# Reordering the attend stage's per-half pipeline across VectorE, TensorE and ScalarE, with a bf16 path for the running maxima

A Trainium2 kernel in raw Bass, reviewed for correctness before it was run.

## The reference

~~~python
import numpy as np
import jax
import jax.numpy as jnp
def _softmax(x, axis=-1):
    return jax.nn.softmax(x, axis=axis)
def _gelu(x):
    return jax.nn.gelu(x, approximate=True)
def _silu(x):
    return jax.nn.silu(x)
def _sigmoid(x):
    return jax.nn.sigmoid(x)
def _layernorm(x, axis=-1, eps=1e-05):
    m = jnp.mean(x, axis=axis, keepdims=True)
    v = jnp.var(x, axis=axis, keepdims=True)
    return (x - m) / jnp.sqrt(v + eps)
def _scatter_add(tgt, idx, src, axis=0):
    return tgt.at[idx].add(src)
def _segment_sum(src, seg, n):
    return jax.ops.segment_sum(src, seg, n)
kernel_name = 'mk_gnn_resnorm_d2_gnn_r8_72dfe0'
def setup_inputs(seed: int=0):
    np.random.seed(seed)
    _w = jnp.asarray
    def _rec_inputs():
        import jax
        import jax.numpy as jnp
        _gk = jax.random.key(seed)
        x = -0.000202 + 1 * jax.random.normal(jax.random.fold_in(_gk, 1), (6250, 128), jnp.float32)
        src = jax.random.randint(jax.random.fold_in(_gk, 2), (100000,), 0, 6250, jnp.int32)
        dst = jnp.minimum((6250 * jax.random.uniform(jax.random.fold_in(_gk, 3), (100000,)) ** 2.0).astype(jnp.int32), 49999)
        _o = jnp.argsort(dst, stable=True)
        src = src[_o]
        dst = dst[_o]
        edge_attr_128 = -6.47781e-05 + 0.999943 * jax.random.normal(jax.random.fold_in(_gk, 11), (100000, 128), jnp.float32)
        edge_weight = 0.000614103 + 0.999867 * jax.random.normal(jax.random.fold_in(_gk, 13), (100000,), jnp.float32)
        return (x, src, dst, edge_attr_128, edge_weight)
    x, src, dst, edge_attr_128, edge_weight = _rec_inputs()
    def _L0_gnn_setup():
        import jax, jax.numpy as jnp
        import numpy as np
        N_NODES = 6250
        key = jax.random.key(seed)
        ks = jax.random.split(key, 8)
        x = jax.random.normal(ks[0], (N_NODES, 128), dtype=jnp.float32)
        edge_attr = jax.random.normal(ks[1], (200000, 128), dtype=jnp.float32)
        u = jax.random.normal(ks[2], (1, 16), dtype=jnp.float32)
        d_in = 128 + 128 + 16
        W1 = jax.random.normal(ks[3], (d_in, 1024), dtype=jnp.float32) * (1.0 / np.sqrt(d_in))
        b1 = jnp.zeros((1024,), dtype=jnp.float32)
        W2 = jax.random.normal(ks[4], (1024, 128), dtype=jnp.float32) * (1.0 / np.sqrt(1024))
        b2 = jnp.zeros((128,), dtype=jnp.float32)
        edge_index = jax.random.randint(ks[5], (2, 200000), 0, N_NODES, dtype=jnp.int64)
        return {'x': x, 'edge_attr': edge_attr, 'u': u, 'W1': W1, 'b1': b1, 'W2': W2, 'b2': b2, 'edge_index': edge_index}
    _L0_gnn_all = _L0_gnn_setup()
    _L0_gnn_in = {k: v for k, v in _L0_gnn_all.items() if k in ('u', 'W1', 'b1', 'W2', 'b2')}
    del _L0_gnn_all
    def _L1_gnn_setup():
        import jax, jax.numpy as jnp
        import numpy as np
        N, F, H, C = (6250, 128, 4, 32)
        E = 100000
        D = H * C
        def _tconv(x, src, dst, ea, Wq, bq, Wk, bk, Wv, bv, We, Ws, bs):
            n = x.shape[0]
            q = (x @ Wq + bq).reshape(n, H, C)
            k = (x @ Wk + bk).reshape(n, H, C)
            v = (x @ Wv + bv).reshape(n, H, C)
            e = (ea @ We).reshape(-1, H, C)
            kj = k[src] + e
            alpha = jnp.einsum('ehc,ehc->eh', q[dst], kj) / jnp.sqrt(jnp.float32(C))
            amax = jax.ops.segment_max(alpha, dst, num_segments=n)
            ex = jnp.exp(alpha - amax[dst])
            denom = jax.ops.segment_sum(ex, dst, num_segments=n)
            w = ex / (denom[dst] + 1e-16)
            msg = (v[src] + e) * w[:, :, None]
            out = jax.ops.segment_sum(msg, dst, num_segments=n).reshape(n, D)
            return out + x @ Ws + bs
        key = jax.random.key(seed)
        ks = jax.random.split(key, 24)
        s = lambda i, shape, scale: jax.random.normal(ks[i], shape, dtype=jnp.float32) * scale
        inp = {'x': s(0, (N, F), 1.0), 'edge_index': jax.random.randint(ks[1], (2, E), 0, N), 'edge_attr': s(2, (E,), 1.0), 'Wq1': s(3, (F, D), 1.0 / np.sqrt(F)), 'bq1': jnp.zeros((D,), jnp.float32), 'Wk1': s(4, (F, D), 1.0 / np.sqrt(F)), 'bk1': jnp.zeros((D,), jnp.float32), 'Wv1': s(5, (F, D), 1.0 / np.sqrt(F)), 'bv1': jnp.zeros((D,), jnp.float32), 'We1': s(6, (1, D), 1.0), 'Ws1': s(7, (F, D), 1.0 / np.sqrt(F)), 'bs1': jnp.zeros((D,), jnp.float32), 'Wq2': s(8, (D, D), 1.0 / np.sqrt(D)), 'bq2': jnp.zeros((D,), jnp.float32), 'Wk2': s(9, (D, D), 1.0 / np.sqrt(D)), 'bk2': jnp.zeros((D,), jnp.float32), 'Wv2': s(10, (D, D), 1.0 / np.sqrt(D)), 'bv2': jnp.zeros((D,), jnp.float32), 'We2': s(11, (1, D), 1.0), 'Ws2': s(12, (D, D), 1.0 / np.sqrt(D)), 'bs2': jnp.zeros((D,), jnp.float32)}
        return inp
    _L1_gnn_all = _L1_gnn_setup()
    _L1_gnn_in = {k: v for k, v in _L1_gnn_all.items() if k in ('Wq1', 'bq1', 'Wk1', 'bk1', 'Wv1', 'bv1', 'We1', 'Ws1', 'bs1', 'Wq2', 'bq2', 'Wk2', 'bk2', 'Wv2', 'bv2', 'We2', 'Ws2', 'bs2')}
    del _L1_gnn_all
    return {'x': x, 'src': src, 'dst': dst, 'edge_attr_128': edge_attr_128, 'edge_weight': edge_weight, 'L0_gnn_u': _L0_gnn_in['u'], 'L0_gnn_W1': _L0_gnn_in['W1'], 'L0_gnn_b1': _L0_gnn_in['b1'], 'L0_gnn_W2': _L0_gnn_in['W2'], 'L0_gnn_b2': _L0_gnn_in['b2'], 'L1_gnn_Wq1': _L1_gnn_in['Wq1'], 'L1_gnn_bq1': _L1_gnn_in['bq1'], 'L1_gnn_Wk1': _L1_gnn_in['Wk1'], 'L1_gnn_bk1': _L1_gnn_in['bk1'], 'L1_gnn_Wv1': _L1_gnn_in['Wv1'], 'L1_gnn_bv1': _L1_gnn_in['bv1'], 'L1_gnn_We1': _L1_gnn_in['We1'], 'L1_gnn_Ws1': _L1_gnn_in['Ws1'], 'L1_gnn_bs1': _L1_gnn_in['bs1'], 'L1_gnn_Wq2': _L1_gnn_in['Wq2'], 'L1_gnn_bq2': _L1_gnn_in['bq2'], 'L1_gnn_Wk2': _L1_gnn_in['Wk2'], 'L1_gnn_bk2': _L1_gnn_in['bk2'], 'L1_gnn_Wv2': _L1_gnn_in['Wv2'], 'L1_gnn_bv2': _L1_gnn_in['bv2'], 'L1_gnn_We2': _L1_gnn_in['We2'], 'L1_gnn_Ws2': _L1_gnn_in['Ws2'], 'L1_gnn_bs2': _L1_gnn_in['bs2']}
def reference(x, src, dst, edge_attr_128, edge_weight, L0_gnn_u, L0_gnn_W1, L0_gnn_b1, L0_gnn_W2, L0_gnn_b2, L1_gnn_Wq1, L1_gnn_bq1, L1_gnn_Wk1, L1_gnn_bk1, L1_gnn_Wv1, L1_gnn_bv1, L1_gnn_We1, L1_gnn_Ws1, L1_gnn_bs1, L1_gnn_Wq2, L1_gnn_bq2, L1_gnn_Wk2, L1_gnn_bk2, L1_gnn_Wv2, L1_gnn_bv2, L1_gnn_We2, L1_gnn_Ws2, L1_gnn_bs2):
    import jax
    import jax.numpy as jnp
    def _L0_gnn_ref(x, edge_attr, u, W1, b1, W2, b2, edge_index):
        import jax, jax.numpy as jnp
        import numpy as np
        N_NODES = 6250
        n = x.shape[0]
        recv_idx = edge_index[1]
        recv_agg = jax.ops.segment_sum(edge_attr, recv_idx, num_segments=n)
        u_b = jnp.broadcast_to(u, (n, u.shape[-1]))
        collected = jnp.concatenate([recv_agg, x, u_b], axis=-1)
        h = jax.nn.relu(collected @ W1 + b1)
        updated_nodes = h @ W2 + b2
        return updated_nodes
    def _L1_gnn_ref(x, edge_index, edge_attr, Wq1, bq1, Wk1, bk1, Wv1, bv1, We1, Ws1, bs1, Wq2, bq2, Wk2, bk2, Wv2, bv2, We2, Ws2, bs2):
        import jax, jax.numpy as jnp
        import numpy as np
        N, F, H, C = (6250, 128, 4, 32)
        E = 100000
        D = H * C
        def _tconv(x, src, dst, ea, Wq, bq, Wk, bk, Wv, bv, We, Ws, bs):
            n = x.shape[0]
            q = (x @ Wq + bq).reshape(n, H, C)
            k = (x @ Wk + bk).reshape(n, H, C)
            v = (x @ Wv + bv).reshape(n, H, C)
            e = (ea @ We).reshape(-1, H, C)
            kj = k[src] + e
            alpha = jnp.einsum('ehc,ehc->eh', q[dst], kj) / jnp.sqrt(jnp.float32(C))
            amax = jax.ops.segment_max(alpha, dst, num_segments=n)
            ex = jnp.exp(alpha - amax[dst])
            denom = jax.ops.segment_sum(ex, dst, num_segments=n)
            w = ex / (denom[dst] + 1e-16)
            msg = (v[src] + e) * w[:, :, None]
            out = jax.ops.segment_sum(msg, dst, num_segments=n).reshape(n, D)
            return out + x @ Ws + bs
        src, dst = (edge_index[0], edge_index[1])
        ea = edge_attr.reshape(-1, 1)
        h = _tconv(x, src, dst, ea, Wq1, bq1, Wk1, bk1, Wv1, bv1, We1, Ws1, bs1)
        h = jax.nn.relu(h)
        h = _tconv(h, src, dst, ea, Wq2, bq2, Wk2, bk2, Wv2, bv2, We2, Ws2, bs2)
        return jax.nn.relu(h)
    edge_index = jnp.stack([src, dst])
    x = _layernorm(x + _L0_gnn_ref(x, edge_attr_128, L0_gnn_u, L0_gnn_W1, L0_gnn_b1, L0_gnn_W2, L0_gnn_b2, edge_index), axis=-1)
    x = _layernorm(x + _L1_gnn_ref(x, edge_index, edge_weight, L1_gnn_Wq1, L1_gnn_bq1, L1_gnn_Wk1, L1_gnn_bk1, L1_gnn_Wv1, L1_gnn_bv1, L1_gnn_We1, L1_gnn_Ws1, L1_gnn_bs1, L1_gnn_Wq2, L1_gnn_bq2, L1_gnn_Wk2, L1_gnn_bk2, L1_gnn_Wv2, L1_gnn_bv2, L1_gnn_We2, L1_gnn_Ws2, L1_gnn_bs2), axis=-1)
    return x
_drawn_inputs = setup_inputs
def setup_inputs(seed=0):
    import zlib
    import numpy as np
    out = dict(_drawn_inputs(seed))
    spreads = {'L0_gnn_b1': (0.0, 0.1),
     'L0_gnn_b2': (0.0, 0.1),
     'L1_gnn_bq1': (0.0, 0.335),
     'L1_gnn_bk1': (0.0, 0.8),
     'L1_gnn_bv1': (0.0, 0.1),
     'L1_gnn_bs1': (0.0, 0.1),
     'L1_gnn_bq2': (0.0, 0.1),
     'L1_gnn_bk2': (0.0, 0.8),
     'L1_gnn_bv2': (0.0, 0.1),
     'L1_gnn_bs2': (0.0, 0.1)}
    factors = {}
    for name, (base, spread) in spreads.items():
        noise = np.random.default_rng([zlib.crc32(name.encode()), seed]).standard_normal(out[name].shape)
        drawn = base * np.exp(spread * noise) if base else spread * noise
        out[name] = jnp.asarray(drawn.astype(out[name].dtype))
    for name, factor in factors.items():
        out[name] = (out[name] * factor).astype(out[name].dtype)
    return out
~~~

## The kernel before

This version passed the check below.

Parts that the change does not touch are left out, as marked.

~~~python
from contextlib import ExitStack
import concourse.bass as bass
import concourse.mybir as mybir
import numpy as np
F32 = mybir.dt.float32
BF16 = mybir.dt.bfloat16
I32 = mybir.dt.int32
ALU = mybir.AluOpType
ACT = mybir.ActivationFunctionType
AX = mybir.AxisListType
P = 128
NODES, EDGES, FEAT, HEADS = 6250, 100000, 128, 4
HC = FEAT // HEADS
GLOB, HID = 16, 1024
NW = -(-NODES // P)
ROWS = NW * P
NT = -(-EDGES // P)
BODY = 4
HALF = BODY // 2
MIN_BODIES = 2
TABLE = NT + MIN_BODIES * BODY + 2
TB = -(-NT // P)
NCH = HID // P
SLOTS = 4
QW = FEAT + HEADS
HP = HC + 2
PW = HEADS * HP
OUTW = 7
OUT_OF = (-(-OUTW // 2), OUTW // 2)
BIG = float(2 ** 100)
SCALE = float(HC) ** -0.5
EPS = 1e-5
PACK = 1024
SUM_OF_COUNTS = "the bounds stage makes them so"
MAXB = NW * (-(-(NT + 1) // BODY)) + NW * MIN_BODIES
# ... lines 36 to 39 left out
def build(nc, x, x_t, src_t, dst_t, dst_r, ew_t, edge_attr, u_t, w1, b1_t, w2, b2,
          wcat1, bcat1, we1, wcat2, bcat2, we2, out):
    kv = [nc.dram_tensor(f"kv{n}", [ROWS, 2 * FEAT], F32).ap() for n in (1, 2)]
    ctx = ExitStack()
    with ctx:
        def sb(name, shape, dt=F32):
            return ctx.enter_context(nc.sbuf_tensor(name, shape, dt))
        def pb(name, shape, dt=F32):
            return ctx.enter_context(nc.psum_tensor(name, shape, dt))
        def sem(name):
            return ctx.enter_context(nc.semaphore(name))
# ... lines 51 to 70 left out
        ring = sb("ring", [P, SLOTS, BODY, 2 * FEAT])
        epst = sb("epst", [P, 1])
        stats_done = sem("stats_done")
        bank = [pb(f"bank{n}", [P, 512]) for n in range(8)]
        def tile_of(i, w_row, eng):
            first_body, first_tile = w_row
            return nc.s_assert_within(
                first_tile + (i - first_body) * BODY, 0, TABLE - BODY,
                skip_runtime_bounds_check_because="the bodies of a window end at most two bodies past its last tile")
        def window(eng, w):
            return unpack(eng, 0, w)
        def after(eng, w):
            return unpack(eng, 1, w)
        def unpack(eng, row, w):
            both = eng.value_load(tab[0:1, row, bass.ds(w, 1)], min_val=0, max_val=PACK * MAXB + NT)
            a = nc.s_assert_within(eng.snap(both // PACK), 0, MAXB, skip_runtime_bounds_check_because=SUM_OF_COUNTS)
            t = nc.s_assert_within(eng.snap(both % PACK), 0, NT, skip_runtime_bounds_check_because=SUM_OF_COUNTS)
# ... lines 88 to 95 left out
def bounds_stage(nc, ctx, m):
    (src_sb, dst_sb, dst_i, ew_sb, tab, wbase, iota_n, ident, identb, ones, sel, q_all, x1, wcat, bcat,
     web, bank, s_all, epst) = (m[k] for k in (
        "src_sb", "dst_sb", "dst_i", "ew_sb", "tab", "wbase", "iota_n", "ident", "identb", "ones", "sel",
        "q_all", "x1", "wcat", "bcat", "web", "bank", "s_all", "epst"))
    W1 = NW + 1
    FAR = 1024.0
    with ExitStack() as c:
        def sb(name, shape, dt=F32):
            return c.enter_context(nc.sbuf_tensor(name, shape, dt))
# ... lines 106 to 114 left out
        reach_c = sb("reach_c", [2 * W1, 1])
        row = sb("row", [1, 2 * W1])
        first = sb("first", [1, W1 + 1])
        count = sb("count", [1, W1])
# ... lines 119 to 121 left out
        loaded = c.enter_context(nc.semaphore("b_loaded"))
        made = c.enter_context(nc.semaphore("b_made"))
        steps = c.enter_context(nc.semaphore("b_steps"))
        turned = c.enter_context(nc.semaphore("b_turned"))
# ... lines 126 to 128 left out
        def _(pool):
# ... lines 130 to 144 left out
            pool.memset(q_all[:, NW, :], 0.0).then_inc(made, 1)
            pool.memset(epst[:, :], EPS).then_inc(made, 1)
            pool.memset(m["zerob"][:, :], 0.0).then_inc(made, 1)
            pool.wait_ge(made, 11)
# ... lines 149 to 164 left out
        def _(dve):
# ... lines 166 to 189 left out
            step(dve.tensor_reduce(reach[:, 1, :], above[:, :, :].rearrange("p b w -> p w b"), AX.X, ALU.max))
            dve.wait_ge(turned, 1)
            step(dve.tensor_reduce(reach_c[:, :], bank[0][0:2 * W1, 0:P], AX.X, ALU.max))
            blank[0] = n[0]
            dve.wait_ge(turned, 2)
            step(dve.tensor_copy(row[:, :], bank[1][0:1, 0:2 * W1]))
            step(dve.tensor_scalar(first[:, 0:W1], row[:, W1:2 * W1], -1.0, FAR, ALU.mult, ALU.add))
            step(dve.tensor_scalar(first[:, 0:W1], first[:, 0:W1], float(NT - 1), None, ALU.min))
            step(dve.tensor_tensor(count[:, :], row[:, 0:W1], first[:, 0:W1], ALU.subtract))
            step(dve.tensor_scalar(count[:, :], count[:, :], float(BODY - 1), float(MIN_BODIES * BODY),
                                   ALU.add, ALU.max))
# ... lines 201 to 213 left out
        def _(pe):
            pe.wait_ge(made, 11)
            pe.wait_ge(steps, blank[0] - 1)
            pe.transpose(bank[0][0:2 * W1, 0:P], reach[:, :, :].rearrange("p a w -> p (a w)"),
                         ident[:, :]).then_inc(turned, 1)
            pe.wait_ge(steps, blank[0])
            pe.matmul(bank[1][0:1, 0:2 * W1], reach_c[:, :], ident[0:2 * W1, 0:2 * W1],
                      start=True, stop=True).then_inc(turned, 1)
def branch4(eng, i, emit):
    k = eng.snap(i % SLOTS)
# ... lines 224 to 233 left out
def fill_ring(eng, m, windows, lag, start, landed, per_body, ready):
    window, tile_of = m["window"], m["tile_of"]
    def tell(at):
        def wait(k):
            eng.wait_ge(landed[k], (at // SLOTS) * per_body)
            eng.sem_inc(ready, 1)
        branch4(eng, at, wait)
    def one(i, row):
        t = eng.snap(tile_of(i, row, eng))
        branch4(eng, i, lambda k: start(k, i, t))
        tell(i + SLOTS - lag)
# ... lines 245 to 251 left out
def in_halves(eng, m, first, step, end):
    window = m["window"]
    first((0, 0, (0, window(eng, 0)[1])))
    with eng.Fori(0, NW) as w:
        a, t0 = window(eng, w)
        last, t1 = m["after"](eng, w)
        b = last + 1
        row = (a, t0)
        with eng.Fori(a, last) as i:
            step(0, (i, w, row), (i, w, row), (i + 1, w, row))
            step(1, (i, w, row), (i + 1, w, row), (i + 1, w, row))
        i = last
        ahead = (b, w + 1, (b, t1))
        step(0, (i, w, row), (i, w, row), ahead)
        step(1, (i, w, row), ahead, ahead)
        end(w, 2 * b)
def make_onehot(dve, m, out, s, now):
    i, w, row = now
    t = m["tile_of"](i, row, dve)
    return dve.scalar_tensor_tensor(
        out[:, :, :], repeat(m["iota_n"][:, :].unsqueeze(1), 1, HALF), m["wbase"][:, bass.ds(w, 1)],
        repeat(m["dst_sb"][:, bass.ds(t + HALF * s, HALF)].unsqueeze(2), 2, P), ALU.add, ALU.is_equal)
def collect_stage(nc, m):
    agg_all, ring, bank = (m[k] for k in ("agg_all", "ring", "bank"))
    edge_rows = m["edge_attr"].rearrange("(t p) f -> p t f", p=P)
    LAG = 2
    with ExitStack() as c:
        onehot = [c.enter_context(nc.sbuf_tensor(f"c_onehot{s}", [P, HALF, P], F32)) for s in (0, 1)]
        landed = [c.enter_context(nc.semaphore(f"c_landed{k}")) for k in range(SLOTS)]
        rows_ready, freed, hot, summed, closed, kept = (
            c.enter_context(nc.semaphore(n)) for n in
# ... lines 283 to 285 left out
        def _(sp):
# ... lines 287 to 289 left out
            sp.sem_inc(freed, SLOTS)
            total, _, _, tell = fill_ring(sp, m, NW, LAG, load, landed, 16, rows_ready)
            for back in range(LAG, 0, -1):
                tell(total + SLOTS - back)
        @block.vector
        def _(dve):
            def first(now):
                for s in (0, 1):
                    make_onehot(dve, m, onehot[s], s, now).then_inc(hot, 1)
            def step(s, now, near, far):
                dve.wait_ge(summed, 2 * now[0] + s + 1)
                make_onehot(dve, m, onehot[s], s, far).then_inc(hot, 1)
                if s == 1:
                    dve.sem_inc(freed, 1)
# ... lines 304 to 309 left out
        def _(pe):
            def zero(start):
                return pe.matmul(bank[0][:, 0:FEAT], m["zerob"][:, :], m["zerob"][:, :], start=start, stop=not start,
                                 skip_group_check=True)
            with pe.Fori(0, NW) as w:
                a, _ = m["window"](pe, w)
                b, _ = m["window"](pe, w + 1)
                pe.wait_ge(kept, w)
                zero(True)
                with pe.Fori(a, b) as i:
                    for s in (0, 1):
                        if s == 0:
                            pe.wait_ge(rows_ready, i + 1 + LAG)
                        pe.wait_ge(hot, 2 * i + s + 1)
                        for k in range(HALF):
                            rows = ring[:, bass.ds(i % SLOTS, 1), HALF * s + k, 0:FEAT].rearrange("p a f -> p (a f)")
                            last = pe.matmul(bank[0][:, 0:FEAT], onehot[s][:, k, :], rows,
                                             start=False, stop=False, skip_group_check=True)
                        last.then_inc(summed, 1)
                zero(False).then_inc(closed, 1)
def store_projections(dve, chain, m, layer, w, proj, kv_out, prod):
    q_all, s_all, bcat, web = m["q_all"], m["s_all"], m["bcat"][layer], m["web"][layer]
    here = bass.ds(w, 1)
    chain(dve.tensor_tensor(kv_out[:, :], proj[:, FEAT:3 * FEAT], bcat[:, FEAT:3 * FEAT], ALU.add))
    chain(dve.scalar_tensor_tensor(q_all[:, here, 0:FEAT].rearrange("p a f -> p (a f)"), proj[:, 0:FEAT], SCALE,
                                   bcat[:, 0:FEAT], ALU.mult, ALU.add), wait=True)
    chain(dve.tensor_tensor(s_all[:, here, :].rearrange("p a f -> p (a f)"), proj[:, 3 * FEAT:4 * FEAT],
                            bcat[:, 3 * FEAT:4 * FEAT], ALU.add))
    chain(dve.tensor_tensor(prod, q_all[:, here, 0:FEAT].rearrange("p a f -> p (a f)"), web[:, :], ALU.mult), wait=True)
    chain(dve.tensor_reduce(q_all[:, here, FEAT:QW].rearrange("p a h -> p (a h)"),
                            prod.rearrange("p (h c) -> p h c", h=HEADS), AX.X, ALU.add), wait=True)
class Chain:
    def __init__(self, eng, sem, per, turn):
        self.eng, self.sem, self.base, self.n, self.per = eng, sem, turn * per, 0, per
    def __call__(self, ins, wait=False):
        ins.then_inc(self.sem, 1)
# ... lines 346 to 348 left out
def update_stage(nc, m):
    agg_all, x1, bank, ident = (m[k] for k in ("agg_all", "x1", "bank", "ident"))
    with ExitStack() as c:
        def sb(name, shape, dt=F32):
            return c.enter_context(nc.sbuf_tensor(name, shape, dt))
# ... lines 354 to 375 left out
        (loaded, xt0, xt1, bias_ps, bias, aggw, aggt_ps, aggt, hid_ps, hid, y_ps, steps, stdev, xst_ps, xst, proj_ps,
         kept, stored) = (c.enter_context(nc.semaphore(n)) for n in names)
# ... lines 378 to 380 left out
        PER = 11
        NORMED, KV_DONE = 6, 7
# ... lines 383 to 404 left out
        def _(pe):
            pe.wait_ge(loaded, 16 * 8)
            for j in range(NCH):
                last = pe.matmul(bank[6][:, j:j + 1], w1u[:, j * P:(j + 1) * P], u_c[:, :], start=True, stop=True)
            last.then_inc(bias_ps, 1)
            def turn_agg(w):
                pe.wait_ge(aggw, w + 1)
                pe.transpose(bank[0][:, 0:P], agg_w[:, :], ident[:, :]).then_inc(aggt_ps, 1)
            def hidden(k, w, landings):
                pe.wait_ge(xt_landed[k], landings * 16)
                pe.wait_ge(aggt, w + 1)
                for j in range(NCH):
                    out = bank[1 + j // 4][:, j % 4 * P:(j % 4 + 1) * P]
                    pe.matmul(out, w1x[:, j * P:(j + 1) * P], x_tw[:, k, :], start=True, stop=False)
                    last = pe.matmul(out, w1a[:, j * P:(j + 1) * P], agg_t[:, :], start=False, stop=True)
                last.then_inc(hid_ps, 1)
            def outward(w):
                pe.wait_ge(hid, w + 1)
                for j in range(NCH):
                    last = pe.matmul(bank[3][:, 0:FEAT], hid_t[:, j, :], w2c[:, j, :],
                                     start=(j == 0), stop=(j == NCH - 1))
                last.then_inc(y_ps, 1)
            def project(w):
                pe.wait_ge(steps, PER * w + NORMED)
# ... lines 429 to 444 left out
        def _(act):
# ... lines 446 to 449 left out
            def copy_agg(w):
                act.activation(agg_w[:, :], agg_all[:, bass.ds(w, 1), :].rearrange("p a f -> p (a f)"),
                               ACT.Copy).then_inc(aggw, 1)
                act.wait_ge(aggt_ps, w + 1)
                act.activation(agg_t[:, :], bank[0][:, 0:P], ACT.Copy).then_inc(aggt, 1)
            def relu(w):
                act.wait_ge(hid_ps, w + 1)
                for j in range(NCH):
                    last = act.activation(hid_t[:, j, :], bank[1 + j // 4][:, j % 4 * P:(j % 4 + 1) * P], ACT.Relu,
                                          bias=hbias[:, j:j + 1])
                last.then_inc(hid, 1)
            def norm(w):
                act.wait_ge(steps, PER * w + 4)
                act.activation(std[:, :], mv[:, 1:2], ACT.Sqrt, bias=m["epst"][:, :]).then_inc(stdev, 1)
                act.wait_ge(steps, PER * w + NORMED)
                act.activation(x1[:, bass.ds(w, 1), :].rearrange("p a f -> p (a f)"), xs[:, :], ACT.Copy).then_inc(kept, 1)
                act.wait_ge(xst_ps, w + 1)
                act.activation(xs_t[:, :], bank[4][:, 0:P], ACT.Copy).then_inc(xst, 1)
            copy_agg(0)
            act.wait_ge(bias, NCH)
# ... lines 470 to 477 left out
        def _(dve):
            dve.wait_ge(loaded, 16 * 8)
            with dve.Fori(0, NW) as w:
# ... lines 481 to 486 left out
                dve.sem_inc(stats_done, 1)
                chain(dve.bn_aggr(mv[:, :], stats[:, :]), wait=True)
                dve.wait_ge(stdev, w + 1)
                chain(dve.reciprocal(std[:, :], std[:, :]), wait=True)
                chain(dve.tensor_scalar(xs[:, :], res[:, :], mv[:, 0:1], std[:, 0:1], ALU.subtract, ALU.mult))
                dve.wait_ge(proj_ps, w + 1)
                dve.wait_ge(stored, 16 * w)
                store_projections(dve, chain, m, 0, w, bank[5], kv_out, prod[:, :])
def attend_stage(nc, m, layer):
    (q_all, acc_all, ring, bank, ident, identb, sel, ew_sb, src_sb) = (m[k] for k in (
        "q_all", "acc_all", "ring", "bank", "ident", "identb", "sel", "ew_sb", "src_sb"))
    kv_rows = m["kv"][layer]
    LAG = 1
    CREDIT = 2 * SLOTS - 2
    with ExitStack() as c:
        def sb(name, shape, dt=F32):
            return c.enter_context(nc.sbuf_tensor(f"a{layer}_{name}", shape, dt))
        idx = sb("idx", [P, SLOTS, BODY], I32)
        hotb = [sb(f"hotb{s}", [P, HALF, P], BF16) for s in (0, 1)]
        hotf = [sb(f"hotf{s}", [P, HALF, P]) for s in (0, 1)]
        onehot_t = [sb(f"onehot_t{s}", [P, HALF, P]) for s in (0, 1)]
        mask = [sb(f"mask{s}", [P, HALF, P], BF16) for s in (0, 1)]
        prod = sb("prod", [P, HALF, FEAT])
        dots = sb("dots", [P, HALF, HEADS])
        ewq = sb("ewq", [P, HALF, HEADS])
        score = [sb(f"score{s}", [P, P]) for s in (0, 1)]
        score_t = [sb(f"score_t{s}", [P, P], BF16) for s in (0, 1)]
        maxes = [sb(f"maxes{s}", [P, 1 + HALF, HEADS]) for s in (0, 1)]
        fall = sb("fall", [P, HEADS])
        decay = sb("decay", [P, HEADS])
        shifted = sb("shifted", [P, HALF, HEADS])
        pay = [sb(f"pay{s}", [P, HALF, HEADS, HP]) for s in (0, 1)]
        acc = sb("acc", [P, HEADS, HP])
        landed = [c.enter_context(nc.semaphore(f"a{layer}_landed{k}")) for k in range(SLOTS)]
        (rows_ready, idx_there, begun, filled, hot, hotted, turned_ps, turned, masked, q_ps, prodded, dotted,
         ewq_there, scored, score_ps, score_tr, spread, maxed, new_max, falls, decayed, max_ps, shifts, weighed,
         valued, edged, summed, shrunk, added, flushed, reset) = (
            c.enter_context(nc.semaphore(f"a{layer}_{n}")) for n in (
                "rows_ready", "idx_there", "begun", "filled", "hot", "hotted", "turned_ps", "turned", "masked", "q_ps",
                "prodded", "dotted", "ewq_there", "scored", "score_ps", "score_tr", "spread", "maxed", "new_max",
                "falls", "decayed", "max_ps", "shifts", "weighed", "valued", "edged", "summed", "shrunk", "added",
                "flushed", "reset"))
        block = c.enter_context(nc.Block())
        def q_bank(s):
            return bank[2 + s][:, 0:HALF * QW].rearrange("p (t q) -> p t q", t=HALF)
        def max_bank(s):
            return bank[4][:, 2 * P + s * HALF * HEADS:2 * P + (s + 1) * HALF * HEADS]
        @block.gpsimd
        def _(pool):
            def gather(k, i, t):
                pool.wait_ge(valued, 2 * i)
                pool.tensor_copy(idx[:, k, :], src_sb[:, bass.ds(t, BODY)]).then_inc(idx_there, 1)
                pool.wait_ge(idx_there, i + 1)
                pool.sem_inc(begun, 1)
                for n in range(BODY):
                    pool.indirect_dma_start(
                        out=ring[:, k, n, :], out_offset=None, in_=kv_rows[:, :],
                        in_offset=bass.IndirectOffsetOnAxis(ap=idx[:, k, n:n + 1], axis=0)).then_inc(landed[k], 16)
            total, first_tile, one, tell = fill_ring(pool, m, NW, LAG, gather, landed, 16 * BODY, rows_ready)
            one(total, (total, first_tile))
            tell(total + SLOTS)
        @block.vector
        def _(dve):
            def products(s, near):
                i = near[0]
                nth = 2 * i + s + 1
                dve.wait_ge(q_ps, nth)
                if s == 0:
                    dve.wait_ge(rows_ready, i + 1 + LAG)
                dve.tensor_tensor(prod[:, :, :], q_bank(s)[:, :, 0:FEAT],
                                  ring[:, bass.ds(i % SLOTS, 1), HALF * s:HALF * (s + 1), 0:FEAT]
                                  .rearrange("p a t f -> p (a t) f"), ALU.mult).then_inc(prodded, 1)
                dve.wait_ge(prodded, nth)
                dve.tensor_reduce(dots[:, :, :].rearrange("p t h -> p (t h)"),
                                  prod[:, :, :].rearrange("p t (h c) -> p (t h) c", h=HEADS), AX.X,
                                  ALU.add).then_inc(dotted, 1)
            def scores(s, near):
                i, w, row = near
                nth = 2 * i + s + 1
                t = m["tile_of"](i, row, dve)
                dve.tensor_tensor(ewq[:, :, :], q_bank(s)[:, :, FEAT:QW],
                                  repeat(ew_sb[:, bass.ds(t + HALF * s, HALF)].unsqueeze(2), 2, HEADS),
                                  ALU.mult).then_inc(ewq_there, 1)
                dve.wait_ge(ewq_there, nth)
                dve.wait_ge(dotted, nth)
                dve.tensor_tensor(score[s][:, 0:HALF * HEADS], dots[:, :, :].rearrange("p t h -> p (t h)"),
                                  ewq[:, :, :].rearrange("p t h -> p (t h)"), ALU.add).then_inc(scored, 1)
            def first(now):
                for buf, value in ((score[0][:, :], 0.0), (score[1][:, :], 0.0), (acc[:, :, :], 0.0),
                                   (bank[7][:, 0:PW], 0.0), (maxes[0][:, 0, :], -2 * BIG)):
                    dve.memset(buf, value).then_inc(filled, 1)
                dve.wait_ge(filled, 5)
                dve.sem_inc(valued, CREDIT)
                for s in (0, 1):
                    make_onehot(dve, m, hotb[s], s, now).then_inc(hot, 1)
                products(0, now)
                scores(0, now)
            def step(s, now, near, far):
                i, w, row = now
                g = 2 * i + s
                for k in range(HALF):
                    dve.wait_ge(spread, HALF * g + k + 1)
                    dve.tensor_reduce(maxes[s][:, 1 + k, :],
                                      bank[5 + k][:, :].rearrange("p (h e) -> p h e", h=HEADS), AX.X,
                                      ALU.max).then_inc(maxed, 1)
                dve.wait_ge(maxed, HALF * g + HALF)
                dve.wait_ge(reset, w)
                dve.tensor_reduce(maxes[1 - s][:, 0, :], maxes[s][:, :, :].rearrange("p k h -> p h k"), AX.X,
                                  ALU.max).then_inc(new_max, 1)
                dve.wait_ge(new_max, g + 1)
                dve.tensor_tensor(fall[:, :], maxes[s][:, 0, :], maxes[1 - s][:, 0, :],
                                  ALU.subtract).then_inc(falls, 1)
                products(1 - s, near)
                dve.wait_ge(max_ps, g + 1)
                dve.tensor_tensor(shifted[:, :, :].rearrange("p t h -> p (t h)"), score[s][:, 0:HALF * HEADS],
                                  max_bank(s), ALU.subtract).then_inc(shifts, 1)
                scores(1 - s, near)
                dve.wait_ge(hotted, g + 1)
                make_onehot(dve, m, hotb[s], s, far).then_inc(hot, 1)
                dve.wait_ge(summed, g)
                dve.wait_ge(shrunk, g)
                dve.tensor_tensor(acc[:, :, :].rearrange("p h c -> p (h c)"),
                                  acc[:, :, :].rearrange("p h c -> p (h c)"), bank[7][:, 0:PW],
                                  ALU.add).then_inc(added, 1)
                dve.wait_ge(decayed, g + 1)
                dve.wait_ge(added, g + 1)
                dve.tensor_tensor(acc[:, :, :], acc[:, :, :], repeat(decay[:, :].unsqueeze(2), 2, HP),
                                  ALU.mult).then_inc(shrunk, 1)
                dve.wait_ge(weighed, g + 1)
                weight = pay[s][:, :, :, HC:HC + 1]
                t = m["tile_of"](i, row, dve)
                dve.tensor_tensor(pay[s][:, :, :, HC + 1:HP].rearrange("p t h a -> p t (h a)"),
                                  weight.rearrange("p t h a -> p t (h a)"),
                                  repeat(ew_sb[:, bass.ds(t + HALF * s, HALF)].unsqueeze(2), 2, HEADS),
                                  ALU.mult).then_inc(edged, 1)
                v = ring[:, bass.ds(i % SLOTS, 1), HALF * s:HALF * (s + 1), FEAT:2 * FEAT]
                dve.tensor_tensor(pay[s][:, :, :, 0:HC], v.rearrange("p a t (h c) -> p (a t) h c", h=HEADS),
                                  repeat(weight, 3, HC), ALU.mult).then_inc(valued, 1)
            def end(w, halves):
                dve.memset(maxes[0][:, 0, :], -2 * BIG).then_inc(reset, 1)
                dve.wait_ge(summed, halves)
                dve.wait_ge(shrunk, halves)
                dve.tensor_tensor(acc_all[:, bass.ds(w, 1), :].rearrange("p a c -> p (a c)"),
                                  acc[:, :, :].rearrange("p h c -> p (h c)"), bank[7][:, 0:PW],
                                  ALU.add).then_inc(flushed, 1)
            in_halves(dve, m, first, step, end)
        @block.tensor
        def _(pe):
            def turn(s, nth):
                pe.wait_ge(hot, nth)
                for k in range(HALF):
                    last = pe.matmul(bank[s][:, k * P:(k + 1) * P], hotb[s][:, k, :], identb[:, :], start=True, stop=True)
                last.then_inc(turned_ps, 1)
            def fetch_q(s, nth, w):
                pe.wait_ge(turned, nth)
                q = q_all[:, bass.ds(w, 1), :].rearrange("p a q -> p (a q)")
                for k in range(HALF):
                    last = pe.matmul(q_bank(s)[:, k, :], onehot_t[s][:, k, :], q, start=True, stop=True)
                last.then_inc(q_ps, 1)
            def turn_scores(s, nth):
                pe.wait_ge(scored, nth)
                pe.transpose(bank[4][:, s * P:(s + 1) * P], score[s][:, :], ident[:, :]).then_inc(score_ps, 1)
            def spread_scores(s, nth):
                pe.wait_ge(masked, nth)
                pe.wait_ge(score_tr, nth)
                for k in range(HALF):
                    pe.matmul(bank[5 + k][:, :], identb[:, :], repeat(mask[s][:, k, :].unsqueeze(1), 1, HEADS),
                              start=True, stop=False)
                    for h in range(HEADS):
                        last = pe.matmul(bank[5 + k][:, h * P:(h + 1) * P], sel[:, k * HEADS + h, :],
                                         score_t[s][:, :], start=False, stop=(h == HEADS - 1))
                    last.then_inc(spread, 1)
            def first(now):
                turn(0, 1)
                turn(1, 2)
                fetch_q(0, 1, 0)
                turn_scores(0, 1)
                spread_scores(0, 1)
            def step(s, now, near, far):
                g = 2 * now[0] + s
                pe.wait_ge(scored, g + 1)
                fetch_q(1 - s, g + 2, near[1])
                pe.wait_ge(new_max, g + 1)
                for k in range(HALF):
                    last = pe.matmul(max_bank(s)[:, k * HEADS:(k + 1) * HEADS], onehot_t[s][:, k, :],
                                     maxes[1 - s][:, 0, :], start=True, stop=True)
                last.then_inc(max_ps, 1)
                pe.wait_ge(score_tr, g + 1)
                turn_scores(1 - s, g + 2)
                pe.wait_ge(masked, g + 1)
                turn(s, g + 3)
                spread_scores(1 - s, g + 2)
                pe.wait_ge(valued, CREDIT + g + 1)
                pe.wait_ge(edged, g + 1)
                pe.wait_ge(hotted, g + 1)
                pe.wait_ge(added, g + 1)
                for k in range(HALF):
                    last = pe.matmul(bank[7][:, 0:PW], hotf[s][:, k, :],
                                     pay[s][:, k, :, :].rearrange("p h c -> p (h c)"),
                                     start=(k == 0), stop=(k == HALF - 1))
                last.then_inc(summed, 1)
            in_halves(pe, m, first, step, lambda w, halves: None)
        @block.scalar
        def _(act):
            def widen(s, nth):
                act.wait_ge(hot, nth)
                act.activation(hotf[s][:, :, :], hotb[s][:, :, :], ACT.Copy).then_inc(hotted, 1)
            def copy_turned(s, nth):
                act.wait_ge(turned_ps, nth)
                here = bank[s][:, 0:HALF * P]
                act.activation(onehot_t[s][:, :, :].rearrange("p t e -> p (t e)"), here, ACT.Copy).then_inc(turned, 1)
                act.activation(mask[s][:, :, :].rearrange("p t e -> p (t e)"), here, ACT.Copy, scale=BIG,
                               bias=-BIG).then_inc(masked, 1)
            def copy_scores(s, nth):
                act.wait_ge(score_ps, nth)
                act.activation(score_t[s][:, :], bank[4][:, s * P:(s + 1) * P], ACT.Copy).then_inc(score_tr, 1)
            def first(now):
                widen(0, 1)
                copy_turned(0, 1)
                copy_turned(1, 2)
                copy_scores(0, 1)
            def step(s, now, near, far):
                g = 2 * now[0] + s
                act.wait_ge(summed, g)
                widen(1 - s, g + 2)
                act.wait_ge(falls, g + 1)
                act.wait_ge(shrunk, g)
                act.activation(decay[:, :], fall[:, :], ACT.Exp).then_inc(decayed, 1)
                act.wait_ge(shifts, g + 1)
                act.activation(pay[s][:, :, :, HC:HC + 1].rearrange("p t h a -> p t (h a)"), shifted[:, :, :],
                               ACT.Exp).then_inc(weighed, 1)
                copy_scores(1 - s, g + 2)
                act.wait_ge(max_ps, g + 1)
                copy_turned(s, g + 3)
            in_halves(act, m, first, step, lambda w, halves: None)
def project_stage(nc, m):
    bank, ident, s_all, acc_all = (m[k] for k in ("bank", "ident", "s_all", "acc_all"))
    PER_WINDOW = 5
    PER_GROUP = 6 + OUTW * PER_WINDOW
    with ExitStack() as c:
        def sb(name, shape, dt=F32):
            return c.enter_context(nc.sbuf_tensor(f"p_{name}", shape, dt))
        rden = sb("rden", [P, OUTW * HEADS])
        msg = sb("msg", [P, OUTW, FEAT])
        h_t = [sb(f"h_t{k}", [FEAT, P]) for k in (0, 1)]
        kv_out = [sb(f"kv_out{k}", [P, 2 * FEAT]) for k in (0, 1)]
        prod = sb("prod", [P, FEAT])
        steps, ht_ps, ht, proj_ps, stored0, stored1 = (
            c.enter_context(nc.semaphore(f"p_{n}")) for n in
            ("steps", "ht_ps", "ht", "proj_ps", "stored0", "stored1"))
        stored = (stored0, stored1)
        block = c.enter_context(nc.Block())
        @block.vector
        def _(dve):
# ... lines 741 to 748 left out
        def _(pe):
            with pe.Fori(0, NW // OUTW) as group:
                for n in range(OUTW):
                    nth = group * OUTW + n
                    if n == 0:
                        pe.wait_ge(steps, group * PER_GROUP + 6)
                    else:
                        pe.wait_ge(steps, group * PER_GROUP + 6 + max(n - 1, 0) * PER_WINDOW)
                    pe.transpose(bank[n % 2][:, 0:P], msg[:, n, :], ident[:, :]).then_inc(ht_ps, 1)
                    pe.wait_ge(ht, nth + 1)
                    pe.matmul(bank[2 + n % 2][:, :], h_t[n % 2][:, :], m["wcat"][1][:, :], start=True,
                              stop=True).then_inc(proj_ps, 1)
# ... lines 761 to 767 left out
        def _(sp):
# ... lines 769 to 773 left out
            for k in (0, 1):
                sp.wait_ge(stored[k], 16 * OUT_OF[k] * (NW // OUTW))
def weigh_messages(dve, chain, m, layer, here, rden, msg):
    acc = m["acc_all"][:, here, :].rearrange("p w (h c) -> p (w h) c", h=HEADS)
    msg_h = msg[:, :, :].rearrange("p w (h c) -> p (w h) c", h=HEADS)
    chain(dve.tensor_scalar(rden[:, :].unsqueeze(2), acc[:, :, HC:HC + 1], 1e-16, None, ALU.add))
    chain(dve.tensor_tensor(msg[:, :, :].rearrange("p w (h c) -> p w h c", h=HEADS),
                            repeat(m["web"][layer][:, :].rearrange("p (h c) -> p h c", h=HEADS).unsqueeze(1), 1, OUTW),
                            repeat(m["acc_all"][:, here, :].rearrange("p w (h c) -> p w h c", h=HEADS)
                                   [:, :, :, HC + 1:HP], 3, HC), ALU.mult), wait=True)
    chain(dve.reciprocal(rden[:, :], rden[:, :]))
    chain(dve.tensor_tensor(msg_h, msg_h, acc[:, :, 0:HC], ALU.add), wait=True)
    chain(dve.tensor_tensor(msg_h, msg_h, repeat(rden[:, :].unsqueeze(2), 2, HC), ALU.mult), wait=True)
    chain(dve.tensor_tensor(msg[:, :, :], msg[:, :, :], m["s_all"][:, here, :], ALU.add), wait=True)
def output_stage(nc, m):
    x1 = m["x1"]
    PER_GROUP = 6 + 1 + 2 * OUTW + 1 + OUTW
    with ExitStack() as c:
        def sb(name, shape, dt=F32):
            return c.enter_context(nc.sbuf_tensor(f"o_{name}", shape, dt))
# ... lines 794 to 799 left out
        steps, stdev, stored, seen = (c.enter_context(nc.semaphore(f"o_{n}")) for n in
# ... lines 801 to 803 left out
        def _(dve):
            with dve.Fori(0, NW // OUTW) as group:
                chain = Chain(dve, steps, PER_GROUP, group)
                here = bass.ds(group * OUTW, OUTW)
                weigh_messages(dve, chain, m, 1, here, rden, msg)
                flat = "p w f -> p (w f)"
                chain(dve.scalar_tensor_tensor(msg[:, :, :].rearrange(flat), msg[:, :, :].rearrange(flat), 0.0,
                                               x1[:, here, :].rearrange(flat), ALU.max, ALU.add), wait=True)
                for n in range(OUTW):
                    chain(dve.bn_stats(stats[:, n, :], msg[:, n, :]))
# ... lines 814 to 820 left out
                for n in range(OUTW):
                    chain(dve.tensor_scalar(rows[:, n, :], msg[:, n, :], mv[:, n, 0:1], std[:, n:n + 1],
                                            ALU.subtract, ALU.mult), wait=(n == OUTW - 1))
        @block.scalar
        def _(act):
            with act.Fori(0, NW // OUTW) as group:
                act.wait_ge(steps, group * PER_GROUP + 7 + 2 * OUTW)
                act.activation(std[:, :], mv[:, :, 1:2].rearrange("p w a -> p (w a)"), ACT.Sqrt,
                               bias=m["epst"][:, :]).then_inc(stdev, 1)
        @block.sync
        def _(sp):
# ... lines 832 to 836 left out
_SHAPES = ("x", "x_t", "src_t", "dst_t", "dst_r", "ew_t", "edge_attr", "u_t", "w1", "b1_t", "w2", "b2",
           "wcat1", "bcat1", "we1", "wcat2", "bcat2", "we2")
def kernel(**inp):
# ... lines 840 to 868 left out
    args = [nc.dram_tensor(f"in_{k}", arrays[k].shape, mybir.dt.from_np(arrays[k].dtype), kind="ExternalInput").ap()
            for k in _SHAPES]
    out = nc.dram_tensor("out_0", (ROWS, FEAT), F32, kind="ExternalOutput").ap()
# ... lines 872 to 875 left out
~~~

## The change

The change shortens the dependency chain of each half body in `attend_stage`. The query gather runs two halves ahead, using `far[1]`, and VectorE computes the next half's products and scores, and the one-hot of the half after it, before it waits for the current maxima. The max broadcast becomes a bf16 matmul from a new `hot_tb` copy and bf16 `maxes`, so the fp32 `hot_t` is released earlier. ScalarE also runs a dummy `Exp` at the start so that its table is resident before the loop.

~~~diff
--- before.py
+++ after.py
@@ -503,27 +503,29 @@
             return c.enter_context(nc.sbuf_tensor(f"a{layer}_{name}", shape, dt))
         idx = sb("idx", [P, SLOTS, BODY], I32)
         hotb = [sb(f"hotb{s}", [P, HALF, P], BF16) for s in (0, 1)]
         hotf = [sb(f"hotf{s}", [P, HALF, P]) for s in (0, 1)]
-        onehot_t = [sb(f"onehot_t{s}", [P, HALF, P]) for s in (0, 1)]
+        hot_t = [sb(f"hot_t{s}", [P, HALF, P]) for s in (0, 1)]
+        hot_tb = [sb(f"hot_tb{s}", [P, HALF, P], BF16) for s in (0, 1)]
         mask = [sb(f"mask{s}", [P, HALF, P], BF16) for s in (0, 1)]
         prod = sb("prod", [P, HALF, FEAT])
         dots = sb("dots", [P, HALF, HEADS])
         ewq = sb("ewq", [P, HALF, HEADS])
         score = [sb(f"score{s}", [P, P]) for s in (0, 1)]
         score_t = [sb(f"score_t{s}", [P, P], BF16) for s in (0, 1)]
-        maxes = [sb(f"maxes{s}", [P, 1 + HALF, HEADS]) for s in (0, 1)]
+        maxes = [sb(f"maxes{s}", [P, 1 + HALF, HEADS], BF16) for s in (0, 1)]
         fall = sb("fall", [P, HEADS])
         decay = sb("decay", [P, HEADS])
         shifted = sb("shifted", [P, HALF, HEADS])
         pay = [sb(f"pay{s}", [P, HALF, HEADS, HP]) for s in (0, 1)]
         acc = sb("acc", [P, HEADS, HP])
+        zero = sb("zero", [P, 1])
         landed = [c.enter_context(nc.semaphore(f"a{layer}_landed{k}")) for k in range(SLOTS)]
-        (rows_ready, idx_there, begun, filled, hot, hotted, turned_ps, turned, masked, q_ps, prodded, dotted,
+        (rows_ready, idx_there, begun, filled, hot, hotted, turned_ps, turned, masked, narrowed, q_ps, prodded, dotted,
          ewq_there, scored, score_ps, score_tr, spread, maxed, new_max, falls, decayed, max_ps, shifts, weighed,
          valued, edged, summed, shrunk, added, flushed, reset) = (
             c.enter_context(nc.semaphore(f"a{layer}_{n}")) for n in (
-                "rows_ready", "idx_there", "begun", "filled", "hot", "hotted", "turned_ps", "turned", "masked", "q_ps",
+                "rows_ready", "idx_there", "begun", "filled", "hot", "hotted", "turned_ps", "turned", "masked", "narrowed", "q_ps",
                 "prodded", "dotted", "ewq_there", "scored", "score_ps", "score_tr", "spread", "maxed", "new_max",
                 "falls", "decayed", "max_ps", "shifts", "weighed", "valued", "edged", "summed", "shrunk", "added",
                 "flushed", "reset"))
         block = c.enter_context(nc.Block())
@@ -559,15 +561,14 @@
                 dve.wait_ge(prodded, nth)
                 dve.tensor_reduce(dots[:, :, :].rearrange("p t h -> p (t h)"),
                                   prod[:, :, :].rearrange("p t (h c) -> p (t h) c", h=HEADS), AX.X,
                                   ALU.add).then_inc(dotted, 1)
-            def scores(s, near):
-                i, w, row = near
-                nth = 2 * i + s + 1
-                t = m["tile_of"](i, row, dve)
+                t = m["tile_of"](i, near[2], dve)
                 dve.tensor_tensor(ewq[:, :, :], q_bank(s)[:, :, FEAT:QW],
                                   repeat(ew_sb[:, bass.ds(t + HALF * s, HALF)].unsqueeze(2), 2, HEADS),
                                   ALU.mult).then_inc(ewq_there, 1)
+            def scores(s, near):
+                nth = 2 * near[0] + s + 1
                 dve.wait_ge(ewq_there, nth)
                 dve.wait_ge(dotted, nth)
                 dve.tensor_tensor(score[s][:, 0:HALF * HEADS], dots[:, :, :].rearrange("p t h -> p (t h)"),
                                   ewq[:, :, :].rearrange("p t h -> p (t h)"), ALU.add).then_inc(scored, 1)
@@ -583,8 +584,12 @@
                 scores(0, now)
             def step(s, now, near, far):
                 i, w, row = now
                 g = 2 * i + s
+                products(1 - s, near)
+                dve.wait_ge(hotted, g + 1)
+                make_onehot(dve, m, hotb[s], s, far).then_inc(hot, 1)
+                scores(1 - s, near)
                 for k in range(HALF):
                     dve.wait_ge(spread, HALF * g + k + 1)
                     dve.tensor_reduce(maxes[s][:, 1 + k, :],
                                       bank[5 + k][:, :].rearrange("p (h e) -> p h e", h=HEADS), AX.X,
@@ -595,20 +600,16 @@
                                   ALU.max).then_inc(new_max, 1)
                 dve.wait_ge(new_max, g + 1)
                 dve.tensor_tensor(fall[:, :], maxes[s][:, 0, :], maxes[1 - s][:, 0, :],
                                   ALU.subtract).then_inc(falls, 1)
-                products(1 - s, near)
-                dve.wait_ge(max_ps, g + 1)
-                dve.tensor_tensor(shifted[:, :, :].rearrange("p t h -> p (t h)"), score[s][:, 0:HALF * HEADS],
-                                  max_bank(s), ALU.subtract).then_inc(shifts, 1)
-                scores(1 - s, near)
-                dve.wait_ge(hotted, g + 1)
-                make_onehot(dve, m, hotb[s], s, far).then_inc(hot, 1)
                 dve.wait_ge(summed, g)
                 dve.wait_ge(shrunk, g)
                 dve.tensor_tensor(acc[:, :, :].rearrange("p h c -> p (h c)"),
                                   acc[:, :, :].rearrange("p h c -> p (h c)"), bank[7][:, 0:PW],
                                   ALU.add).then_inc(added, 1)
+                dve.wait_ge(max_ps, g + 1)
+                dve.tensor_tensor(shifted[:, :, :].rearrange("p t h -> p (t h)"), score[s][:, 0:HALF * HEADS],
+                                  max_bank(s), ALU.subtract).then_inc(shifts, 1)
                 dve.wait_ge(decayed, g + 1)
                 dve.wait_ge(added, g + 1)
                 dve.tensor_tensor(acc[:, :, :], acc[:, :, :], repeat(decay[:, :].unsqueeze(2), 2, HP),
                                   ALU.mult).then_inc(shrunk, 1)
@@ -640,9 +641,9 @@
             def fetch_q(s, nth, w):
                 pe.wait_ge(turned, nth)
                 q = q_all[:, bass.ds(w, 1), :].rearrange("p a q -> p (a q)")
                 for k in range(HALF):
-                    last = pe.matmul(q_bank(s)[:, k, :], onehot_t[s][:, k, :], q, start=True, stop=True)
+                    last = pe.matmul(q_bank(s)[:, k, :], hot_t[s][:, k, :], q, start=True, stop=True)
                 last.then_inc(q_ps, 1)
             def turn_scores(s, nth):
                 pe.wait_ge(scored, nth)
                 pe.transpose(bank[4][:, s * P:(s + 1) * P], score[s][:, :], ident[:, :]).then_inc(score_ps, 1)
@@ -656,26 +657,25 @@
                         last = pe.matmul(bank[5 + k][:, h * P:(h + 1) * P], sel[:, k * HEADS + h, :],
                                          score_t[s][:, :], start=False, stop=(h == HEADS - 1))
                     last.then_inc(spread, 1)
             def first(now):
-                turn(0, 1)
-                turn(1, 2)
-                fetch_q(0, 1, 0)
+                for s in (0, 1):
+                    turn(s, s + 1)
+                    fetch_q(s, s + 1, 0)
                 turn_scores(0, 1)
                 spread_scores(0, 1)
             def step(s, now, near, far):
                 g = 2 * now[0] + s
-                pe.wait_ge(scored, g + 1)
-                fetch_q(1 - s, g + 2, near[1])
+                pe.wait_ge(narrowed, g + 1)
+                turn(s, g + 3)
+                turn_scores(1 - s, g + 2)
+                fetch_q(s, g + 3, far[1])
+                pe.wait_ge(score_tr, g + 2)
                 pe.wait_ge(new_max, g + 1)
                 for k in range(HALF):
-                    last = pe.matmul(max_bank(s)[:, k * HEADS:(k + 1) * HEADS], onehot_t[s][:, k, :],
+                    last = pe.matmul(max_bank(s)[:, k * HEADS:(k + 1) * HEADS], hot_tb[s][:, k, :],
                                      maxes[1 - s][:, 0, :], start=True, stop=True)
                 last.then_inc(max_ps, 1)
-                pe.wait_ge(score_tr, g + 1)
-                turn_scores(1 - s, g + 2)
-                pe.wait_ge(masked, g + 1)
-                turn(s, g + 3)
                 spread_scores(1 - s, g + 2)
                 pe.wait_ge(valued, CREDIT + g + 1)
                 pe.wait_ge(edged, g + 1)
                 pe.wait_ge(hotted, g + 1)
@@ -693,32 +693,38 @@
                 act.activation(hotf[s][:, :, :], hotb[s][:, :, :], ACT.Copy).then_inc(hotted, 1)
             def copy_turned(s, nth):
                 act.wait_ge(turned_ps, nth)
                 here = bank[s][:, 0:HALF * P]
-                act.activation(onehot_t[s][:, :, :].rearrange("p t e -> p (t e)"), here, ACT.Copy).then_inc(turned, 1)
+                act.activation(hot_t[s][:, :, :].rearrange("p t e -> p (t e)"), here, ACT.Copy).then_inc(turned, 1)
                 act.activation(mask[s][:, :, :].rearrange("p t e -> p (t e)"), here, ACT.Copy, scale=BIG,
                                bias=-BIG).then_inc(masked, 1)
+            def narrow(s):
+                act.activation(hot_tb[s][:, :, :].rearrange("p t e -> p (t e)"), bank[s][:, 0:HALF * P],
+                               ACT.Copy).then_inc(narrowed, 1)
             def copy_scores(s, nth):
                 act.wait_ge(score_ps, nth)
                 act.activation(score_t[s][:, :], bank[4][:, s * P:(s + 1) * P], ACT.Copy).then_inc(score_tr, 1)
             def first(now):
+                act.activation(zero[:, :], m["epst"][:, :], ACT.Exp)
+                for s in (0, 1):
+                    copy_turned(s, s + 1)
+                    narrow(s)
                 widen(0, 1)
-                copy_turned(0, 1)
-                copy_turned(1, 2)
                 copy_scores(0, 1)
             def step(s, now, near, far):
                 g = 2 * now[0] + s
                 act.wait_ge(summed, g)
                 widen(1 - s, g + 2)
+                act.wait_ge(spread, HALF * g + HALF)
+                copy_turned(s, g + 3)
+                copy_scores(1 - s, g + 2)
                 act.wait_ge(falls, g + 1)
                 act.wait_ge(shrunk, g)
                 act.activation(decay[:, :], fall[:, :], ACT.Exp).then_inc(decayed, 1)
                 act.wait_ge(shifts, g + 1)
                 act.activation(pay[s][:, :, :, HC:HC + 1].rearrange("p t h a -> p t (h a)"), shifted[:, :, :],
                                ACT.Exp).then_inc(weighed, 1)
-                copy_scores(1 - s, g + 2)
-                act.wait_ge(max_ps, g + 1)
-                copy_turned(s, g + 3)
+                narrow(s)
             in_halves(act, m, first, step, lambda w, halves: None)
 def project_stage(nc, m):
     bank, ident, s_all, acc_all = (m[k] for k in ("bank", "ident", "s_all", "acc_all"))
     PER_WINDOW = 5
~~~

## The check

The check is the build for the chip, then a run in the instruction-level simulator with its race detector on. The run must end, and the outputs must be finite and agree with the reference within bounds. The ways it can end:

A. it passes
B. a data race: two accesses to the same memory (SBUF, PSUM or DRAM) that nothing orders, a PSUM bank conflict among them
C. a semaphore race: a wait that different increments can meet, or an increment or clear that is not ordered with a wait and can change what the wait sees
D. deadlock or hang: instructions wait on each other for ever, whether the build finds the cycle, the simulator stops, or the run times out
E. NaN or inf turns up in an output or on the way
F. wrong values: finite, but they differ from the reference by more than the check allows
G. a read of memory that was never written or still holds another tile's data, or an access out of bounds
H. the build refuses the kernel: no space, an operand or instruction that the hardware rules do not allow, or a check of the builder such as low-precision accumulation
I. the chip stops the program with an error

## The review, before the run

Let g = 2*i + s. Half h carries count h+1 on the per-half semaphores.

**Counts and deadlock.** `first` leaves hot=2, turned_ps=turned=masked=narrowed=2, q_ps=2, scored=1, score_tr=1, spread=2, hotted=1.
- Step 0, VectorE: it needs q_ps>=2 and hotted>=1, gives hot=3 and scored=2, then needs spread>=2 and gives new_max=1 and falls=1.
- Step 0, TensorE: narrowed>=1, hot>=3 and scored>=2 all hold. `fetch_q(s, g + 3, far[1])` needs turned>=3.
- Step 0, ScalarE: it supplies turned=3 after summed>=0, hot>=2, spread>=2 and turned_ps>=3, and then score_tr=2.
- `max_ps`, `shifts`, `decayed`, `weighed`, `valued` and `summed` follow. For general g, every wait refers to an earlier step or to an earlier point in the same step. No cycle was found.

**Rows.** At s=1 VectorE waits for rows_ready >= i+3, which needs the gather of body i+2. That gather needs valued >= 2i+4, and valued is already 6 + 2i+1. Moving `products` earlier cannot starve it.

**Banks 0/1.** TensorE overwrites `bank[s]` in `turn(s, g + 3)`. The last reader of half g is `narrow(s)`, with count g+1, and `pe.wait_ge(narrowed, g + 1)` covers it.

**Banks 2/3.** `fetch_q(s, g + 3)` overwrites half g's queries. Both VectorE readers of those finished before `scores` signalled g+1, because it waits on `ewq_there` and `dotted`. TensorE has since seen hot>=g+3, which is later in VectorE order. The half being read meanwhile is in the other bank.

**Bank 4** is shared by transposes (ScalarE reads) and maxima (VectorE reads).
- `pe.wait_ge(score_tr, g + 2)` puts ScalarE's read before the max matmul, and VectorE reads only after `max_ps`.
- The next transpose waits for scored>=g+3. VectorE issues that after `weighed` g+1, hence after its read.
- No two engines overlap here.

**Banks 5/6 and 7.** `new_max` >= g+1 follows both max reductions before `spread_scores` rewrites 5/6. The `added` and `summed` handshake on bank 7 is unchanged.

**SBUF reuse.**
- `hot_tb[s]`: rewritten after `shifts` g+1, hence after `max_ps` g+1.
- `hot_t[s]`: the old reader finished before q_ps g+1, which VectorE consumed before hot g+3 and therefore before turned_ps g+3.
- `mask[s]` and `score_t`: covered by `act.wait_ge(spread, HALF * g + HALF)`.
- `hotb[s]`: covered by `hotted` g+1 and q_ps g+2.
- `score[1-s]`: the previous half's `weighed` and `spread` waits cover both readers.
- `dots`, `ewq`: in steady state `max_ps` >= g implies scored>=g+1. In step 0 that link is missing, but VectorE waits for `prodded` 2, a later instruction on the same in-order engine. The kernel already relies on such coverage in `relu`, where only the last activation increments.

**Indices.** `far[1]` reaches NW. `q_all[:, NW, :]` is zeroed in the bounds stage, and the old code already read it through `near[1]`. Half g+2 belongs to body i+1, whose window is `far[1]` in all four calls.

**Numerics.** Spread values are a bf16 score plus 0 or -2^100, so every maximum is already exact in bf16, as is -2^101. `hot_tb` holds 0 and 1. The max matmul has both operands in bf16 and should give the same values as before.

**Space and initialisation.** The additions are about 1 KiB per partition, against larger stage-local weights in `update_stage`. The new semaphore appears at the same place in both tuples. `epst` is set in the bounds stage, and `zero` is written but never read.

**Least trusted place.** `maxes` in BF16 makes `tensor_reduce(..., ALU.max)` write a 2-byte output, new among the visible reductions. A builder check on low-precision reductions could object if it does not exempt max. A maximum accumulates no rounding, so refusal seems unlikely. Next comes the step 0 reuse of `dots` and `ewq`.

Chances: A 78%, B 6%, C 1%, D 3%, E 1%, F 2%, G 1%, H 7%, I 1%.

Forecast: A.

## The result

The version passed the check.

## Why

The version built, ran to its end and matched the reference. There are no runs with a part left out, so the slips named below are derived from the code and not run. Half g means g = 2*i + s, and half h carries count h+1.

**Banks 0/1, a third reader.** `narrow` now reads `bank[s]` after `copy_turned`. TensorE overwrites that bank in `turn(s, g + 3)`, behind `pe.wait_ge(narrowed, g + 1)`, which is the last reader of half g.

**`hot_tb[s]`.** In step g, `narrow(s)` writes half g+2 into the buffer that the max matmul of half g reads. ScalarE reaches it after `act.wait_ge(shifts, g + 1)`, and VectorE signals that after `dve.wait_ge(max_ps, g + 1)`. Placing `narrow(s)` directly after `copy_turned(s, g + 3)` would let the matmul read the next one-hot.

**Bank 4.** ScalarE copies transposed scores from it while TensorE also writes maxima there, in other columns of the same bank. `pe.wait_ge(score_tr, g + 2)` puts the copy first. `new_max` says nothing about that copy, so without the wait the two engines could meet in the bank.

**The moved ScalarE copies.** In TensorE's step, `fetch_q(s, g + 3, far[1])` waits for turned g+3 and the next line waits for score_tr g+2; the max matmul stands below both. In ScalarE's step both copies stand above `act.wait_ge(shifts, g + 1)`. Had `copy_scores` stayed below that wait, TensorE would wait for score_tr, ScalarE for `shifts`, and VectorE for `max_ps`, which TensorE gives only further down: a cycle.

**The window of the early fetch.** Half g+2 belongs to body i+1. In the step called as `step(0, (i, w, row), (i, w, row), ahead)`, `near[1]` is w and `far[1]` is w+1. Keeping `near[1]` would pair the next window's one-hot with the wrong queries and give finite wrong values. Index NW reads the zeroed `q_all[:, NW, :]`.

**Banks 2/3.** `fetch_q` of half g+2 replaces the queries of half g. Both VectorE reads of those ended before `scores` gave scored g+1. TensorE has by then passed hot g+3, which stands later on VectorE.

**Gather credit.** At s=1, `products` waits for rows_ready >= i+3. That needs the gather of body i+2 and so valued >= 2i+4; `valued` is already 6 + 2i+1. The slot it fills held body i-2, whose halves are all counted by then.

**Numbers.** `score_t` was bf16 before the change, so each spread value is a bf16 score or -2^100. The maxima, the reset value -2^101 and the 0/1 one-hot are all exact in bf16, so `maxes` and the bf16 matmul lose nothing. Had `score_t` been fp32, the narrower `maxes` would round.

**Step 0 reuse of `dots` and `ewq`.** No wait on `scored` stands before `products(1, ...)` writes them again. What orders them is `dve.wait_ge(prodded, nth)` with nth = 2, an increment from an instruction issued after the score addition on the same engine. From step 1 on, max_ps >= g implies scored >= g+1.

**Not settled.** The pass shows that the checker accepted step 0 but not by which rule. It shows that a bf16 output of `tensor_reduce` with `ALU.max` is accepted, not what other reductions would meet. No timing is shown, so the benefit of the reordering is open.

## On a chip

The Trainium skill's page "PSUM — Partial Sum Buffer" says that the chip does not arbitrate when two engines meet in one bank and quadrant but raises an error, and that colliding reads mostly return wrong data, near the edge of the overlap even without the error, so the bank 4 order must hold under real timing; by the code, semaphores order it. The step 0 reuse of `dots` and `ewq` rests on VectorE finishing its instructions in order, and nothing shown tests that on a chip.

## The review in hindsight

The forecast was right. The deciding step was walking step 0 with the real starting counts ("hot=2, turned_ps=turned=masked=narrowed=2, q_ps=2") and then finding, for each overwritten bank and buffer, the wait that covers its last reader. That closed deadlock and races separately. Bank 4 was the key case, since it changed from an old order to a new one and is shared by three engines.

It also found the one place where the usual chain is missing, the step 0 reuse of `dots` and `ewq`, and named what stands in for it. The numerics step was sound because it looked at what feeds `maxes` and not only at the narrower dtype.

Its doubt about the builder refusing the bf16 reduction did not come true. It was reasonable to keep, since no line shown settled it. The review did not say that ScalarE's copies had to move above the `shifts` wait for the new TensorE order to make progress; its trace relied on that without stating it.

## What to carry to other kernels

When work is moved earlier on one engine, check that what the other engines must supply has moved above their own later waits, and redo the first trip with the starting counts, because a chain that covers a buffer in steady state may be absent there. When a PSUM bank gains a reader, the next writer to the same bank and quadrant must be ordered after every reader of it on another engine, the new one included, and disjoint columns of one bank and quadrant do not make two engines safe. When a dtype is narrowed, look at whether its sources were already that narrow. When a fetch runs further ahead, recheck its index at the trip where the window changes.
